# A change to a kernel

A Trainium2 kernel in raw Bass. Each change is traced through the code before it is run; then its result is given, and at the end why.

## The inputs

The reference program's inputs, by name, type and shape:

~~~text
x: float32 [4, 256, 128]
ctx_1024: float32 [4, 512, 128]
g_xattn: float32 [1]
g_ffn: float32 [1]
L0_xattn_Wq: float32 [1024, 128]
L0_xattn_bq: float32 [1024]
L0_xattn_Wk: float32 [1024, 128]
L0_xattn_bk: float32 [1024]
L0_xattn_Wv: float32 [1024, 128]
L0_xattn_bv: float32 [1024]
L0_xattn_Wo: float32 [128, 1024]
L0_xattn_bo: float32 [128]
L0_ffn_router_w: float32 [8, 128]
L0_ffn_w_gate: float32 [8, 128, 256]
L0_ffn_w_up: float32 [8, 128, 256]
L0_ffn_w_down: float32 [8, 256, 128]
L0_ffn_sw_gate: float32 [128, 256]
L0_ffn_sw_up: float32 [128, 256]
L0_ffn_sw_down: float32 [256, 128]
L0_ffn_gate_w: float32 [1, 128]
~~~

## The kernel

This version passes the check below. Parts that the changes do not touch are left out, as marked.

~~~python
from contextlib import ExitStack
import concourse.bass as bass
from concourse import mybir
P = 128
ALU = mybir.AluOpType
ACT = mybir.ActivationFunctionType
AX = mybir.AxisListType
F32 = mybir.dt.float32
F16 = mybir.dt.float16
BF16 = mybir.dt.bfloat16
ACT_SCALE = 4.0
W_SCALE = 16.0
PROJ_SCALE = ACT_SCALE * W_SCALE
ROW_SCALE = 2048.0
EPS = 1e-5
NEVER = 4.0
def flamingo_block(nc, xs, ctxT, small, wqkv, woT, bo, wffn, out):
    T, E = xs.shape
    HP = wqkv.shape[1]
    NB = 4
    L = T // NB
    S = ctxT.shape[1] // NB
    D = 64
    NT = T // P
    KT = S // P
    QT = L // P
    NE = wffn.shape[0]
    NR = NE - 1
    FT = 2
    UN = 2 * NB
    EXP_SCALE = 1.0 / (8.0 * PROJ_SCALE * PROJ_SCALE)
    HALF = T // 2
    assert E == P and L == 256 and S == 512 and T == 1024 and HP == 8 and NE == 9
    with ExitStack() as ctx:
        def sb(name, shape, dt):
            return ctx.enter_context(nc.sbuf_tensor(name, shape, dt))
        def sem(name):
            return ctx.enter_context(nc.semaphore(name))
# ... lines 39 to 41 left out
        xT_hi = sb("xT_hi", [P, T], F16)
        xT_lo = sb("xT_lo", [P, T], F16)
# ... lines 44 to 51 left out
        cols = sb("cols", [P, 2 + 3 * HP + NE], F32)
# ... lines 53 to 71 left out
        prob_sum = sb("prob_sum", [P, 4, L], F32)
# ... lines 73 to 90 left out
        sum_hi = sb("sum_hi", [P, 4, L], F16)
        sum_lo = sb("sum_lo", [P, 4, L], F16)
# ... lines 93 to 111 left out
        silu = probs[:, 0, :].rearrange("p (a b) -> p a b", a=2)
        hid = probs[:, 1, :].rearrange("p (a b) -> p a b", a=2)
        hid_hi = k_both[:, 0, :, :].rearrange("p a (f t) -> p a f t", f=FT)
        hid_lo = k_both[:, 1, :, :].rearrange("p a (f t) -> p a f t", f=FT)
        wf_hi = k_hi[:, 0:1536].rearrange("p (a b) -> p a b", a=2)
        wf_lo = k_lo[:, 0:1536].rearrange("p (a b) -> p a b", a=2)
        banks = [ctx.enter_context(nc.psum_tensor(f"bank{i}", [P, 512], F32)) for i in range(8)]
        near = [banks[0], banks[1]]
        score = [banks[2], banks[3]]
        outs = [banks[4], banks[5]]
# ... lines 122 to 133 left out
        GROUP = {(1, 0): 0, (1, 1): 1, (2, 0): 2, (2, 1): 3, (3, 0): 4, (3, 1): 5, (4, 0): 6, (5, 0): 7,
                 (6, 0): 8, (7, 0): 9}
        FIRST_ORDER = (2, 0, 3, 4, 5, 1, 6, 7, 8, 9)
        def loop_pairs(eng, body):
            body(0, 0, True, False)
            with eng.Fori(0, (HP - 2) // 2) as i:
                body(2 * i + 1, 1, False, False)
                body(2 * i + 2, 0, False, False)
            body(HP - 1, 1, False, True)
        def loop_experts(eng, body):
            body(0, 0, True, False)
            body(1, 1, False, False)
            with eng.Fori(0, (NE - 3) // 2) as i:
                body(2 * i + 2, 0, False, False)
                body(2 * i + 3, 1, False, False)
            body(NE - 1, 0, False, True)
        @block.sync
        def _(sp):
            xv = xs.rearrange("(t p) e -> p t e", p=P)
            def load_x(h):
                sp.dma_start(x_in[:, 4 * h:4 * h + 4, :], xv[:, 4 * h:4 * h + 4, :]).then_inc(s[f"x{h}_loaded"], 16)
            def load_ctx(n):
                sp.dma_start(ctx32[:, n * S:(n + 1) * S], ctxT[:, n * S:(n + 1) * S]).then_inc(s[f"ctx{n}_loaded"], 16)
# ... lines 157 to 168 left out
            for h in range(2):
                rows = slice(D * h, D * h + D)
                for half in (slice(0, D), slice(D, P)):
                    sp.dma_start(k_both[half, 0, h, 0:S], (k_hi if half.start == 0 else k_lo)[rows, 0:S]).then_inc(s[f"start_near{h}"], 16)
                    sp.dma_start(q_twice[half, 0, h, 0:HALF], q_hi[rows, 0:HALF]).then_inc(s[f"start_near{h}"], 16)
                sp.dma_start(k_row[0:D, 0, h, 0:S], k_hi[rows, 0:S]).then_inc(s[f"start_row{h}"], 16)
# ... lines 175 to 208 left out
            def load_expert(e, par):
                sp.wait_ge(s["wf_done"], 2 * e - 2)
                sp.dma_start(wf[:, par:par + 1, :], wffn[bass.ds(e, 1)].rearrange("e p f -> p e f")).then_inc(s[f"wf{par}_loaded"], 16)
# ... lines 212 to 216 left out
            for h in range(2):
                sp.wait_ge(s["summed"], 2 * NE - 1 + h)
                sp.dma_start(ov[:, 4 * h:4 * h + 4, :], x_mid[:, 4 * h:4 * h + 4, :]).then_inc(s["stored"], 16)
            sp.wait_ge(s["stored"], 32)
        @block.gpsimd
        def _(pool):
# ... lines 223 to 242 left out
            last.then_inc(s["consts"], 1)
            def low_sums(m, n):
                pool.wait_ge(s["sum_hi_done"], m + 1)
                slots = slice(n % 2 * 2, n % 2 * 2 + 2)
                pool.tensor_tensor(sum_lo[:, slots, :], prob_sum[:, slots, :], sum_hi[:, slots, :],
                                  ALU.subtract).then_inc(s["sum_lo_done"], 1)
            def low_o(m, hp, n):
                pool.wait_ge(s["oT_hi_done"], m + 1)
                pool.tensor_tensor(oT_lo[:, bass.ds(hp, 1), n * L:(n + 1) * L], o_norm[:, n % 2:n % 2 + 1, :],
                                   oT_hi[:, bass.ds(hp, 1), n * L:(n + 1) * L], ALU.subtract).then_inc(s["oT_done"], 1)
            def body(hp, par, first, last):
                for u in range(UN):
                    U, n, slot = hp * UN + u, u // 2, (u // 2) % 2 * 2 + u % 2
                    if u % 2 == 1 and (not first or n >= 1):
                        low_sums(4 * hp + n - 1, (n - 1) % 2)
                    if not first or u >= 1:
                        pool.wait_ge(s["sums_done"], U)
                    pool.wait_ge(s["probs_done"], 2 * U + 2)
                    pool.tensor_tensor(part_sum[:, :], probs[:, slot, 0:2 * L], probs[:, slot, 2 * L:4 * L],
                                       ALU.add).then_inc(s["sums_half"], 1)
                    pool.wait_ge(s["sums_half"], U + 1)
                    if u % 2 == 0 and (not first or n >= 2):
                        pool.wait_ge(s["sum_lo_done"], 4 * hp + n - 1)
                    pool.tensor_tensor(prob_sum[:, slot, :], part_sum[:, 0:L], part_sum[:, L:2 * L],
                                       ALU.add).then_inc(s["sums_done"], 1)
                    if u % 2 == 1:
                        if n >= 2:
                            low_o(4 * hp + n - 2, hp, n - 2)
                        elif not first:
                            low_o(4 * hp + n - 2, hp - 1, n + 2)
            loop_pairs(pool, body)
            low_sums(4 * HP - 1, 1)
            low_o(4 * HP - 2, HP - 1, 2)
            low_o(4 * HP - 1, HP - 1, 3)
            def expert(e, par, first, last):
                for c in range(4):
                    C, tc, ft = 4 * e + c, c // 2, c % 2
                    pool.wait_ge(s["hid_hi_done"], C + 1)
                    pool.tensor_tensor(hid_lo[:, par, ft, tc * 512:(tc + 1) * 512], hid[:, c % 2, :],
                                       hid_hi[:, par, ft, tc * 512:(tc + 1) * 512], ALU.subtract).then_inc(s["hid_lo_done"], 1)
            loop_experts(pool, expert)
        @block.scalar
        def _(act):
            act.dma_start(cols[:, :], small).then_inc(s["cols_loaded"], 16)
            act.wait_ge(s["cols_loaded"], 16)
            act.activation(tanh_g[:, :], g_col, ACT.Tanh).then_inc(s["tanh_done"], 1)
            act.preload_act_table_set("natural_log_exp_and_others")
            def split_w(hp, par):
                act.activation(w_hi[:, par:par + 1, :], w_qkv[:, bass.ds(hp, 1), :], ACT.Copy,
                               scale=W_SCALE).then_inc(s["w_hi_done"], 1)
            def rstd_guess(half, at):
                act.wait_ge(s["stats_done"], at + 1)
                act.activation(ln_var[:, 4 * half:4 * half + 4], mean_var[:, 4 * half:4 * half + 4, 1], ACT.Ln,
                               bias=eps_col[:, 0:1]).then_inc(s["ln_half"], 1)
                act.wait_ge(s["ln_half"], at + 1)
                act.activation(rstd0[:, 4 * half:4 * half + 4], ln_var[:, 4 * half:4 * half + 4], ACT.Exp,
                               scale=-0.5).then_inc(s["var_ready"], 1)
            def high_x(half, at):
                act.wait_ge(s["transposed"], at + 1)
                act.activation(xT_hi[:, half * HALF:(half + 1) * HALF], (outs if at < 2 else misc)[half][:, :],
                               ACT.Copy).then_inc(s["xT_hi_done"], 1)
            def high_ctx(n):
                act.wait_ge(s[f"ctx{n}_loaded"], 16)
                act.activation(ctx_hi[:, n * S:(n + 1) * S], ctx32[:, n * S:(n + 1) * S], ACT.Copy,
                               scale=ACT_SCALE).then_inc(s["ctx_hi_done"], 1)
            def evacuate(hp1, par1, j, g, first):
                act.wait_ge(s["projected"], 10 * hp1 + j + 1)
# ... lines 310 to 326 left out
            def place_shift(U, u, par, qt):
                act.wait_ge(s["shift_made"], 2 * U + qt + 1)
                at = u // 2 * L + qt * P
                act.activation(q_row[D:D + 1, par, u % 2, at:at + P], near[qt][D:D + 1, 0:P],
                               ACT.Copy).then_inc(s["shift_done"], 1)
            def reciprocal_guess(m, n, first=False):
                if not first:
                    act.wait_ge(s["psum_read"], m)
                act.wait_ge(s["pv_done"], m + 1)
                act.activation(ln_den[:, :], outs[n % 2][:, L:2 * L], ACT.Ln).then_inc(s["ln_done"], 1)
                act.wait_ge(s["ln_done"], m + 1)
                act.activation(rec_den[:, :], ln_den[:, :], ACT.Exp, scale=-1.0).then_inc(s["rec_done"], 1)
            def high_o(m, hp, n):
                act.wait_ge(s["div_done"], m + 1)
                act.activation(oT_hi[:, bass.ds(hp, 1), n * L:(n + 1) * L], o_norm[:, n % 2:n % 2 + 1, :],
                               ACT.Copy).then_inc(s["oT_hi_done"], 1)
# ... lines 343 to 359 left out
            evacuate(0, 0, 9, 9, True)
            def split_gate_up(e, par):
                act.wait_ge(s[f"wf{par}_loaded"], 8 * (e - par) + 16)
                act.activation(wf_hi[:, par, 0:512], wf[:, par, 0:512], ACT.Copy, scale=W_SCALE).then_inc(s["wf_hi_done"], 1)
            def split_down(par):
                act.activation(wf_hi[:, par, 512:768], wf[:, par, 512:768], ACT.Copy, scale=W_SCALE).then_inc(s["wf_hi_done"], 1)
            def high_sums(m, n):
                act.wait_ge(s["sums_done"], 2 * m + 2)
                slots = slice(n % 2 * 2, n % 2 * 2 + 2)
                act.activation(sum_hi[:, slots, :], prob_sum[:, slots, :], ACT.Copy).then_inc(s["sum_hi_done"], 1)
            def body(hp, par, first, last):
                for u in range(UN):
                    U, n, h = hp * UN + u, u // 2, u % 2
                    slot = n % 2 * 2 + h
                    if u == UN - 1 and first:
                        act.wait_ge(s["consts"], 7)
                    if u == 0 and not last:
                        if first:
                            act.wait_ge(s["w_rest_loaded"], 16)
                        split_w(hp + 1, 1 - par)
                    if first and u == 2:
                        act.wait_ge(s["wo_loaded"], 16)
                        act.activation(wo_hi[:, :, :], wo[:, :, :], ACT.Copy, scale=W_SCALE).then_inc(s["wo_hi_done"], 1)
                        act.activation(router_hi[:, :], router, ACT.Copy, scale=W_SCALE).then_inc(s["router_hi_done"], 1)
                    if last and u == 2:
                        act.wait_ge(s["k0_moved"], 32 * HP)
                        act.wait_ge(s["k1_moved"], 32 * HP)
                        act.wait_ge(s["row_moved"], 32 * HP)
                        split_gate_up(0, 0)
                        split_down(0)
                    for half in range(2):
                        if u < UN - 1:
                            place_shift(U + 1, u + 1, par, half)
                        elif not last:
                            place_shift(U + 1, 0, 1 - par, half)
                        act.wait_ge(s["scores_done"], 2 * U + half + 1)
                        if half == 0 and (not first or n >= 2):
                            act.wait_ge(s["values_done"], 4 * hp + n - 1)
                        act.activation(probs[:, slot, half * 512:(half + 1) * 512], score[half][:, :], ACT.Exp,
                                       scale=EXP_SCALE).then_inc(s["probs_done"], 1)
                        if not last and (u, half) in GROUP:
                            evacuate(hp + 1, 1 - par, GROUP[u, half], GROUP[u, half], False)
                        if (h, half) == (1, 0) and (not first or n >= 1):
                            high_sums(4 * hp + n - 1, (n - 1) % 2)
                        if not first or n >= 2:
                            if (h, half) == (0, 1):
                                reciprocal_guess(4 * hp + n - 2, n % 2, first and n == 2)
                        if (h, half) == (0, 0):
                            if n >= 3:
                                high_o(4 * hp + n - 3, hp, n - 3)
                            elif not first:
                                high_o(4 * hp + n - 3, hp - 1, n + 1)
            loop_pairs(act, body)
            reciprocal_guess(4 * HP - 2, 0)
            high_sums(4 * HP - 1, 1)
            high_o(4 * HP - 3, HP - 1, 1)
            high_o(4 * HP - 2, HP - 1, 2)
            reciprocal_guess(4 * HP - 1, 1)
            high_o(4 * HP - 1, HP - 1, 3)
            rstd_guess(0, 2)
            high_x(0, 2)
            rstd_guess(1, 3)
            act.preload_act_table_set("silu_and_others")
            def high_hidden(C, par, c):
                act.wait_ge(s["hid_done"], C + 1)
                act.activation(hid_hi[:, par, c % 2, (c // 2) * 512:(c // 2 + 1) * 512], hid[:, c % 2, :],
                               ACT.Copy).then_inc(s["hid_hi_done"], 1)
            def expert(e, par, first, last):
                for c in range(4):
                    C = 4 * e + c
                    act.wait_ge(s["gu_done"], C + 1)
                    if not first or c >= 2:
                        act.wait_ge(s["hid_done"], C - 1)
                    act.activation(silu[:, c % 2, :], score[c % 2][:, :], ACT.Silu, scale=1.0 / PROJ_SCALE).then_inc(s["silu_done"], 1)
                    if c == 0:
                        if not first:
                            high_hidden(C - 1, 1 - par, 3)
                        else:
                            high_x(1, 3)
                    else:
                        if c == 1 and not first:
                            act.wait_ge(s["down_done"], 2 * e - 2)
                        high_hidden(C - 1, par, c - 1)
                    if c == 1 and first:
                        act.wait_ge(s["route_exp"], 1)
                        act.activation(r_b[:, :, :], r_a[:, :, :], ACT.Exp).then_inc(s["route_act"], 1)
                        act.activation(gate_e[:, :], logits[:, :, NR], ACT.Exp, scale=-1.0).then_inc(s["route_act"], 1)
                        act.preload_act_table_set("silu_and_others")
                    if c == 1 and not last:
                        split_gate_up(e + 1, 1 - par)
                    if c == 3 and not last:
                        if not first:
                            act.wait_ge(s["down_done"], 2 * e)
                        split_down(1 - par)
            loop_experts(act, expert)
            high_hidden(4 * NE - 1, 0, 3)
        @block.vector
        def _(dve):
            dve.memset(eps_col[:, :], EPS)
            def layer_stats(src, tiles, at):
                for t in tiles:
                    dve.bn_stats(stats[:, t, :], src[:, t, :]).then_inc(s["stats_half"], 1)
# ... lines 462 to 465 left out
            def layer_norm(src, half, at):
                hs = slice(4 * half, 4 * half + 4)
                step = 3 * at
                dve.wait_ge(s["var_ready"], at + 1)
                dve.wait_ge(s["stats_done"], at + 1)
                dve.scalar_tensor_tensor(newton[:, hs], mean_var[:, hs, 1], EPS, rstd0[:, hs], ALU.add,
                                         ALU.mult).then_inc(s["rstd_done"], 1)
                dve.wait_ge(s["rstd_done"], step + 1)
                dve.scalar_tensor_tensor(newton2[:, hs], newton[:, hs], -0.5 * ACT_SCALE, rstd0[:, hs], ALU.mult,
                                         ALU.mult).then_inc(s["rstd_done"], 1)
                dve.wait_ge(s["rstd_done"], step + 2)
                dve.scalar_tensor_tensor(rstd[:, hs], newton2[:, hs], 1.5 * ACT_SCALE, rstd0[:, hs], ALU.add,
                                         ALU.mult).then_inc(s["rstd_done"], 1)
                dve.wait_ge(s["rstd_done"], step + 3)
                for t in range(4 * half, 4 * half + 4):
                    dve.tensor_scalar(x_norm[:, t, :], src[:, t, :], mean_var[:, t, 0:1], rstd[:, t:t + 1],
                                      ALU.subtract, ALU.mult).then_inc(s["normed"], 1)
            def low_x(half, at):
                dve.wait_ge(s["xT_hi_done"], at + 1)
                dve.tensor_tensor(xT_lo[:, half * HALF:(half + 1) * HALF], (outs if at < 2 else misc)[half][:, :],
                                  xT_hi[:, half * HALF:(half + 1) * HALF], ALU.subtract).then_inc(s["xT_done"], 1)
            def low_w(hp, par):
                dve.tensor_scalar(bias_pair[:, par:par + 1, :], bias_qk[:, bass.ds(hp, 1), :], PROJ_SCALE, None,
                                  ALU.mult).then_inc(s["bias_done"], 1)
                dve.wait_ge(s["w_hi_done"], hp + 1)
                dve.scalar_tensor_tensor(w_lo[:, par:par + 1, :], w_qkv[:, bass.ds(hp, 1), :], W_SCALE,
                                         w_hi[:, par:par + 1, :], ALU.mult, ALU.subtract).then_inc(s["w_done"], 1)
            def low_ctx(n):
                dve.wait_ge(s["ctx_hi_done"], n + 1)
                dve.scalar_tensor_tensor(ctx_lo[:, n * S:(n + 1) * S], ctx32[:, n * S:(n + 1) * S], ACT_SCALE,
                                         ctx_hi[:, n * S:(n + 1) * S], ALU.mult, ALU.subtract).then_inc(s["ctx_done"], 1)
            def low_part(hp1, par1, j, g):
                dve.wait_ge(s["hi_done"], 6 * hp1 + j + 1)
# ... lines 499 to 504 left out
                dve.scalar_tensor_tensor(lo[:, at:at + 512], misc[j % 2][:, :], b, hi[:, at:at + 512],
                                         ALU.add, ALU.subtract).then_inc(s["lo_done"], 1)
            def take_max(U, u, qt, first):
                dve.wait_ge(s["near_done"], 2 * U + qt + 1)
                if not first:
                    dve.wait_ge(s["shift_made"], 2 * U + qt - 3)
                dve.tensor_reduce(max_cols[:, u % 2, qt, D:D + 1], near[qt][:, :], AX.X, ALU.max).then_inc(s["max_done"], 1)
            def divide(m, n, first=False):
                if not first:
                    dve.wait_ge(s["div_done"], m)
                dve.wait_ge(s["rec_done"], m + 1)
                dve.tensor_tensor(den_rec[:, :], outs[n % 2][:, L:2 * L], rec_den[:, :], ALU.mult).then_inc(s["div_half"], 1)
                dve.tensor_tensor(o_rec[:, :], outs[n % 2][:, 0:L], rec_den[:, :], ALU.mult).then_inc(s["psum_read"], 1)
                dve.wait_ge(s["div_half"], m + 1)
                dve.wait_ge(s["psum_read"], m + 1)
                dve.scalar_tensor_tensor(o_norm[:, n % 2, :], den_rec[:, :], -2.0, o_rec[:, :], ALU.add,
                                         ALU.mult).then_inc(s["div_done"], 1)
            def low_gate_up(e, par):
                dve.wait_ge(s["wf_hi_done"], 2 * e + 1)
                dve.scalar_tensor_tensor(wf_lo[:, par, 0:512], wf[:, par, 0:512], W_SCALE, wf_hi[:, par, 0:512],
                                         ALU.mult, ALU.subtract).then_inc(s["wf_done"], 1)
            def low_down(e, par):
                dve.wait_ge(s["wf_hi_done"], 2 * e + 2)
                dve.scalar_tensor_tensor(wf_lo[:, par, 512:768], wf[:, par, 512:768], W_SCALE, wf_hi[:, par, 512:768],
                                         ALU.mult, ALU.subtract).then_inc(s["wf_done"], 1)
            dve.wait_ge(s["x0_loaded"], 16)
            layer_stats(x_in, range(0, 4), 0).then_inc(s["stats_done"], 1)
# ... lines 532 to 549 left out
            dve.scalar_tensor_tensor(bvw, wo[:, :, :], W_SCALE, bias_v.unsqueeze(2).broadcast_to([P, HP, P]),
                                     ALU.mult, ALU.mult).then_inc(s["bias_prod"], 1)
            dve.tensor_scalar(bo_row[:, :], bo_row[:, :], W_SCALE, None, ALU.mult).then_inc(s["bias_prod"], 1)
            dve.wait_ge(s["consts"], 4)
            for i in range(4):
                take_max(i // 2, i // 2, i % 2, True)
            dve.wait_ge(s["bias_sum"], 1)
            dve.tensor_scalar(bias_out[:, :], outs[0][:, 0:P], 1.0 / W_SCALE, None, ALU.mult).then_inc(s["bias_out_done"], 1)
            def body(hp, par, first, last):
                for u in range(UN):
                    U, n, h = hp * UN + u, u // 2, u % 2
                    if u == 0 and not last:
                        low_w(hp + 1, 1 - par)
                    if first and u == 1:
                        dve.wait_ge(s["tanh_done"], 1)
                        dve.wait_ge(s["bias_out_done"], 1)
                        dve.tensor_scalar(attn_gate[:, :], tanh_g[:, 0:1], -1.0 / (PROJ_SCALE * W_SCALE), None,
                                          ALU.mult).then_inc(s["gate_ready"], 1)
                        dve.scalar_tensor_tensor(x_mid[:, :, :], bias_out[:, :].unsqueeze(1).broadcast_to([P, NT, P]),
                                                 tanh_g[:, 0:1], x_in[:, :, :], ALU.mult, ALU.add).then_inc(s["mid_start"], 1)
                    if first and u == 4:
                        dve.wait_ge(s["wo_hi_done"], 1)
                        dve.scalar_tensor_tensor(wo_lo[:, :, :], wo[:, :, :], W_SCALE, wo_hi[:, :, :], ALU.mult,
                                                 ALU.subtract).then_inc(s["wo_done"], 1)
                        dve.wait_ge(s["router_hi_done"], 1)
                        dve.scalar_tensor_tensor(router_lo[:, :], router, W_SCALE, router_hi[:, :], ALU.mult,
                                                 ALU.subtract).then_inc(s["router_done"], 1)
                    if last and u == 4:
                        low_gate_up(0, 0)
                        low_down(0, 0)
                    for half in range(2):
                        if not (last and u >= UN - 2):
                            take_max(U + 2, u, half, False)
                        if not last and GROUP.get((u, half), 9) < 6:
                            low_part(hp + 1, 1 - par, GROUP[u, half], GROUP[u, half])
                        if (h, half) == (1, 0) and (not first or n >= 2):
                            if not first:
                                dve.wait_ge(s["oT_done"], 4 * hp + n - 3)
                            divide(4 * hp + n - 2, n % 2, first and n == 2)
            loop_pairs(dve, body)
            dve.wait_ge(s["oT_done"], 4 * HP - 3)
            divide(4 * HP - 2, 0)
            dve.wait_ge(s["oT_done"], 4 * HP - 2)
            divide(4 * HP - 1, 1)
            dve.wait_ge(s["gate_ready"], 1)
            dve.wait_ge(s["mid_start"], 1)
            def add_attention(quarter):
                qs = slice(2 * quarter, 2 * quarter + 2)
                dve.wait_ge(s["y_done"], quarter + 1)
                dve.scalar_tensor_tensor(x_mid[:, qs, :], banks[quarter][:, 0:2 * P].rearrange("p (a b) -> p a b", a=2), attn_gate[:, 0:1], x_mid[:, qs, :],
                                         ALU.mult, ALU.add).then_inc(s["attn_done"], 1)
                dve.wait_ge(s["attn_done"], quarter + 1)
                return layer_stats(x_mid, range(2 * quarter, 2 * quarter + 2), 8 + 2 * quarter)
            add_attention(0)
            add_attention(1).then_inc(s["stats_done"], 1)
            layer_norm(x_mid, 0, 2)
            add_attention(2)
            add_attention(3).then_inc(s["stats_done"], 1)
            low_x(0, 2)
            layer_norm(x_mid, 1, 3)
            count = [0]
            def link(ins):
                count[0] += 1
                ins.then_inc(s["route"], 1)
                dve.wait_ge(s["route"], count[0])
            def over_experts(col):
                return col[:, :].unsqueeze(2).broadcast_to([P, NT, NR])
            order = order_e[:, :].unsqueeze(1).broadcast_to([P, NT, NR])
            def route_logits():
                dve.wait_ge(s["logits_done"], 1)
                link(dve.tensor_scalar(logits[:, :, :], banks[0][:, 0:16 * NT].rearrange("p (t e) -> p t e", e=16)[:, :, 0:NE],
                                       1.0 / PROJ_SCALE, None, ALU.mult))
                link(dve.tensor_reduce(r_m[:, :], logits[:, :, 0:NR], AX.X, ALU.max))
                dve.tensor_tensor(r_a[:, :, :], logits[:, :, 0:NR], over_experts(r_m), ALU.subtract).then_inc(s["route_exp"], 1)
            def route_softmax():
                dve.wait_ge(s["route_act"], 2)
                link(dve.tensor_reduce(r_s[:, :], r_b[:, :, :], AX.X, ALU.add))
                link(dve.reciprocal(r_m[:, :], r_s[:, :]))
                link(dve.tensor_tensor(prob_e[:, :, :], r_b[:, :, :], over_experts(r_m), ALU.mult))
            def pick(dst, src):
                link(dve.tensor_reduce(r_m[:, :], src[:, :, :], AX.X, ALU.max))
                link(dve.tensor_tensor(r_a[:, :, :], src[:, :, :], over_experts(r_m), ALU.is_ge))
                link(dve.tensor_tensor(r_b[:, :, :], r_a[:, :, :], order, ALU.mult))
                link(dve.tensor_reduce(r_s[:, :], r_b[:, :, :], AX.X, ALU.max))
                link(dve.tensor_tensor(dst[:, :, :], r_b[:, :, :], over_experts(r_s), ALU.is_equal))
            def route_first():
                dve.wait_ge(s["consts"], 9)
                pick(first_e, prob_e)
                link(dve.scalar_tensor_tensor(r_c[:, :, :], first_e[:, :, :], -NEVER, prob_e[:, :, :], ALU.mult, ALU.add))
            def route_second():
                pick(r_a, r_c)
                link(dve.tensor_tensor(r_b[:, :, :], r_a[:, :, :], first_e[:, :, :], ALU.add))
                link(dve.tensor_tensor(mix[:, :, 0:NR], r_b[:, :, :], prob_e[:, :, :], ALU.mult))
            def route_gate():
                link(dve.tensor_scalar(r_s[:, :], gate_e[:, :], 1.0, None, ALU.add))
                link(dve.reciprocal(mix[:, :, NR], r_s[:, :]))
                dve.tensor_scalar(mix[:, :, :], mix[:, :, :], tanh_g[:, 1:2], 1.0 / (PROJ_SCALE * W_SCALE), ALU.mult,
                                  ALU.mult).then_inc(s["mix_done"], 1)
            def combine(at, e, yb):
                dve.wait_ge(s["down_done"], at + 1)
                for t in range(4):
                    last = dve.scalar_tensor_tensor(x_mid[:, 4 * yb + t, :], misc[yb][:, t * P:(t + 1) * P],
                                                    mix[:, 4 * yb + t, bass.ds(e, 1)], x_mid[:, 4 * yb + t, :],
                                                    ALU.mult, ALU.add)
                last.then_inc(s["summed"], 1)
            def expert(e, par, first, last):
                second = isinstance(e, int) and e == 1
                for c in range(4):
                    C = 4 * e + c
                    dve.wait_ge(s["silu_done"], C + 1)
                    if not first or c >= 2:
                        dve.wait_ge(s["hid_lo_done"], C - 1)
                    dve.tensor_tensor(hid[:, c % 2, :], outs[c % 2][:, :], silu[:, c % 2, :], ALU.mult).then_inc(s["hid_done"], 1)
                    if first and c == 0:
                        low_x(1, 3)
                    if first and c == 1:
                        route_logits()
                    if not first and c >= 2:
                        if second and c == 2:
                            dve.wait_ge(s["mix_done"], 1)
                        combine(2 * e - 2 + c - 2, e - 1, c - 2)
                    if c == 1 and not last:
                        low_gate_up(e + 1, 1 - par)
                    if first and c == 2:
                        route_softmax()
                    if c == 3 and not last:
                        low_down(e + 1, 1 - par)
                    if first and c == 3:
                        route_first()
                    if second and c == 0:
                        route_second()
                    if second and c == 1:
                        route_gate()
            loop_experts(dve, expert)
            combine(2 * NE - 2, NE - 1, 0)
            combine(2 * NE - 1, NE - 1, 1)
        @block.tensor
        def _(pe):
            def three(out_ap, lhs_hi, lhs_lo, rhs_hi, rhs_lo, start=True, stop=True):
                pe.matmul(out_ap, lhs_hi, rhs_hi, start=start, stop=False)
                pe.matmul(out_ap, lhs_hi, rhs_lo, start=False, stop=False)
                return pe.matmul(out_ap, lhs_lo, rhs_hi, start=False, stop=stop)
            def turn_x(half, at):
                for j in range(4):
                    pe.wait_ge(s["normed"], 4 * at + j + 1)
                    last = pe.transpose((outs if at < 2 else misc)[half][:, j * P:(j + 1) * P], x_norm[:, 4 * half + j, :], ident[:, :])
                last.then_inc(s["transposed"], 1)
# ... lines 697 to 720 left out
            def near_scores(u, par, qt):
                n, h = u // 2, u % 2
                cols = slice(n * L + qt * P, n * L + (qt + 1) * P)
                pe.matmul(near[qt][:, :], q_twice[:, par, h, cols], k_both[:, par, h, n * S:(n + 1) * S],
                          start=True, stop=True).then_inc(s["near_done"], 1)
            def turn_max(U, u, qt):
                pe.wait_ge(s["max_done"], 2 * U + qt + 1)
                pe.matmul(near[qt][:, 0:P], max_cols[:, u % 2, qt, :], neg_ident[:, :], start=True,
                          stop=True).then_inc(s["shift_made"], 1)
            def scores(U, u, par, half):
                n, h = u // 2, u % 2
# ... lines 732 to 739 left out
                last.then_inc(s["scores_done"], 1)
            def weigh_values(m, n, vpar, kt, guard):
                bank = outs[n % 2]
                if kt == 0:
                    pe.wait_ge(s["probs_done"], 4 * m + 4)
                    pe.wait_ge(s["v_done"], m + 1)
                    if guard:
                        pe.wait_ge(s["psum_read"], m - 1)
                for h in range(2):
                    last = pe.matmul(bank[D * h:D * h + D, 0:L], v_sb[:, vpar, n * KT + kt, D * h:D * h + D],
                                     probs[:, n % 2 * 2 + h, kt * L:(kt + 1) * L], start=(kt == 0), stop=(kt == 3))
                if kt == 3:
                    last.then_inc(s["values_done"], 1)
            def sum_probs(m, n):
                bank = outs[n % 2]
                pe.wait_ge(s["sum_hi_done"], m + 1)
                for h in range(2):
                    pe.matmul(bank[D * h:D * h + D, L:2 * L], ones16[:, :], sum_hi[:, n % 2 * 2 + h, :],
                              start=True, stop=False)
                pe.wait_ge(s["sum_lo_done"], m + 1)
                for h in range(2):
                    last = pe.matmul(bank[D * h:D * h + D, L:2 * L], ones16[:, :], sum_lo[:, n % 2 * 2 + h, :],
                                     start=False, stop=True)
                last.then_inc(s["pv_done"], 1)
            pe.wait_ge(s["consts"], 1)
            project(0, 0, 0, FIRST_ORDER[0], True)
            turn_x(0, 0)
            pe.wait_ge(s["xT_done"], 1)
            project(0, 0, 1, FIRST_ORDER[1], True)
            turn_x(1, 1)
            for j in range(2, 8):
                if FIRST_ORDER[j] == 1:
                    pe.wait_ge(s["xT_done"], 2)
                project(0, 0, j, FIRST_ORDER[j], True)
            pe.wait_ge(s["consts"], 6)
            pe.wait_ge(s["bias_prod"], 2)
            for hp in range(HP):
                pe.matmul(outs[0][:, 0:P], ones[:, :], bvw[:, hp, :], start=(hp == 0), stop=False)
            pe.matmul(outs[0][:, 0:P], ones[0:1, :], bo_row[:, :], start=False, stop=True).then_inc(s["bias_sum"], 1)
            project(0, 0, 8, FIRST_ORDER[8], True)
            pe.wait_ge(s["start_near0"], 64)
# ... lines 781 to 789 left out
            def body(hp, par, first, last):
                for u in range(UN):
                    U, n, h = hp * UN + u, u // 2, u % 2
                    for half in range(2):
                        if half == 0:
                            pe.wait_ge(s["shift_done"], 2 * U + 2)
                        if not first or u >= 1:
                            pe.wait_ge(s["probs_done"], 2 * U + half - 1)
                        if half == 0 and (u == 0 and not first or first and u == 2):
                            pe.wait_ge(s["row_moved"], 32 * hp + 32)
                        if first and u < 2 and half == 0:
                            pe.wait_ge(s[f"start_row{u}"], 32)
                        scores(U, u, par, half)
                        if not last and (u, half) in GROUP:
                            project(hp + 1, 1 - par, GROUP[u, half], GROUP[u, half], False)
                        if n >= 1:
                            if first and n == 1 and (h, half) == (0, 0):
                                pe.wait_ge(s["bias_out_done"], 1)
                            weigh_values(4 * hp + n - 1, n - 1, par, 2 * h + half, not first or n >= 3)
                        elif not first:
                            weigh_values(4 * hp + n - 1, NB - 1, 1 - par, 2 * h + half, True)
                        if (h, half) == (0, 1) and (not first or n >= 2):
                            sum_probs(4 * hp + n - 2, n % 2)
                        if not (last and u >= UN - 2):
                            pe.wait_ge(s["shift_done"], 2 * U + half + 3)
                            if u == UN - 2 and half == 0:
                                if first:
                                    pe.wait_ge(s["consts"], 8)
                                pe.wait_ge(s["q_moved"], 96 * hp + 192)
                                pe.wait_ge(s["k0_moved"], 32 * hp + 64)
                            if u == UN - 1 and half == 0:
                                pe.wait_ge(s["k1_moved"], 32 * hp + 64)
                            if first and half == 0:
                                if u < 2:
                                    pe.wait_ge(s[f"k{u}_moved"], 32)
                                if u == 2:
                                    pe.wait_ge(s["q_moved"], 96)
                            near_scores((u + 2) % UN, par if u < UN - 2 else 1 - par, half)
                        if half == 0:
                            if not (last and u == UN - 1):
                                turn_max(U + 1, (u + 1) % UN, 1)
                        elif not (last and u >= UN - 2):
                            turn_max(U + 2, (u + 2) % UN, 0)
            loop_pairs(pe, body)
            for kt in range(KT):
                weigh_values(4 * HP - 1, NB - 1, 1, kt, True)
                if kt == 0:
                    sum_probs(4 * HP - 2, 0)
            def project_out(t):
                pe.wait_ge(s["oT_done"], 4 * (HP - 1) + t // QT + 1)
                cols = slice(t * P, (t + 1) * P)
                for hp in range(HP):
                    last = three(banks[t // 2][:, (t % 2) * P:(t % 2 + 1) * P], oT_hi[:, hp, cols], oT_lo[:, hp, cols],
                                 wo_hi[:, hp, :], wo_lo[:, hp, :], start=(hp == 0), stop=(hp == HP - 1))
                if t % 2 == 1:
                    last.then_inc(s["y_done"], 1)
            pe.wait_ge(s["wo_done"], 1)
            project_out(0)
            sum_probs(4 * HP - 1, 1)
            for t in range(1, NT):
                project_out(t)
            turn_x(0, 2)
            def make_logits():
                pe.wait_ge(s["router_done"], 1)
                pe.wait_ge(s["attn_done"], 1)
                for t in range(NT):
                    if t == NT // 2:
                        pe.wait_ge(s["xT_done"], 4)
                    cols = slice(t * P, (t + 1) * P)
                    last = three(near[0][:, 16 * t:16 * t + NE], xT_hi[:, cols], xT_lo[:, cols], router_hi[:, :], router_lo[:, :])
                last.then_inc(s["logits_done"], 1)
            def gate_up(e, C, c, par, first):
                tc, ft = c // 2, c % 2
                if c == 0:
                    pe.wait_ge(s["wf_done"], 2 * e + 1)
                    if first:
                        pe.wait_ge(s["xT_done"], 3)
                if not first or c >= 2:
                    pe.wait_ge(s["hid_done"], C - 1)
                cols = slice(tc * 512, (tc + 1) * 512)
                g = slice(ft * P, (ft + 1) * P)
                u = slice((FT + ft) * P, (FT + ft + 1) * P)
                three(score[c % 2][:, :], wf_hi[:, par, g], wf_lo[:, par, g], xT_hi[:, cols], xT_lo[:, cols])
                three(outs[c % 2][:, :], wf_hi[:, par, u], wf_lo[:, par, u], xT_hi[:, cols],
                      xT_lo[:, cols]).then_inc(s["gu_done"], 1)
            def down(e, par, yb, first):
                if yb == 0:
                    pe.wait_ge(s["wf_done"], 2 * e + 2)
                pe.wait_ge(s["hid_lo_done"], 4 * e + 2 * yb + 2)
                if not first:
                    pe.wait_ge(s["summed"], 2 * e - 1 + yb)
                for t in range(4):
                    cols = slice((4 * yb + t) * P, (4 * yb + t + 1) * P)
                    for ft in range(FT):
                        d = slice((2 * FT + ft) * P, (2 * FT + ft + 1) * P)
                        last = three(misc[yb][:, t * P:(t + 1) * P], hid_hi[:, par, ft, cols], hid_lo[:, par, ft, cols],
                                     wf_hi[:, par, d], wf_lo[:, par, d], start=(ft == 0), stop=(ft == FT - 1))
                last.then_inc(s["down_done"], 1)
            def expert(e, par, first, last):
                second = not first and isinstance(e, int) and e == 1
                for c in range(4):
                    gate_up(e, 4 * e + c, c, par, first)
                    if c == 1 and first:
                        turn_x(1, 3)
                        make_logits()
                    if c in (1, 2) and not first:
                        down(e - 1, 1 - par, c - 1, second)
            loop_experts(pe, expert)
            down(NE - 1, 0, 0, False)
            down(NE - 1, 0, 1, False)
def kernel(x, ctx_1024, g_xattn, g_ffn, L0_xattn_Wq, L0_xattn_bq, L0_xattn_Wk, L0_xattn_bk, L0_xattn_Wv,
           L0_xattn_bv, L0_xattn_Wo, L0_xattn_bo, L0_ffn_router_w, L0_ffn_w_gate, L0_ffn_w_up, L0_ffn_w_down,
           L0_ffn_sw_gate, L0_ffn_sw_up, L0_ffn_sw_down, L0_ffn_gate_w):
    import numpy as np
    import concourse.bacc as bacc
    from concourse import mybir as mb
    from concourse.bass_utils import run_bass_kernel_spmd
    a = np.asarray
    x, c = a(x), a(ctx_1024)
    B, Lq, Em = x.shape
    pairs = L0_xattn_Wq.shape[0] // 128
    gate = np.concatenate([a(L0_ffn_w_gate), a(L0_ffn_sw_gate)[None]])
    up = np.concatenate([a(L0_ffn_w_up), a(L0_ffn_sw_up)[None]])
    down = np.concatenate([a(L0_ffn_w_down), a(L0_ffn_sw_down)[None]])
    n_e, F, _ = down.shape
    down = down.reshape(n_e, F // 128, 128, Em).transpose(0, 2, 1, 3).reshape(n_e, 128, -1)
    wqkv = np.stack([a(w).reshape(pairs, 128, Em).transpose(2, 0, 1) for w in (L0_xattn_Wq, L0_xattn_Wk, L0_xattn_Wv)], axis=2)
    data = {
        "xs": x.reshape(B * Lq, Em),
        "ctxT": c.reshape(-1, Em).T,
        "small": np.concatenate([
            np.broadcast_to(a(g_xattn).reshape(1, 1), (128, 1)), np.broadcast_to(a(g_ffn).reshape(1, 1), (128, 1)),
            np.stack([a(L0_xattn_bq).reshape(pairs, 128).T, a(L0_xattn_bk).reshape(pairs, 128).T], axis=2).reshape(128, -1),
            a(L0_xattn_bv).reshape(pairs, 128).T, np.concatenate([a(L0_ffn_router_w), a(L0_ffn_gate_w)]).T], axis=1),
        "wqkv": wqkv.reshape(Em, pairs, 3 * 128),
        "woT": a(L0_xattn_Wo).T,
        "bo": a(L0_xattn_bo).reshape(1, Em),
        "wffn": np.concatenate([gate, up, down], axis=2),
    }
    nc = bacc.Bacc("TRN2", target_bir_lowering=False, num_devices=1)
    arrays, args = {}, {}
    for name, value in data.items():
        value = np.ascontiguousarray(value)
        arrays[name] = value
        args[name] = nc.dram_tensor(name, value.shape, mb.dt.from_np(value.dtype), kind="ExternalInput").ap()
    y = nc.dram_tensor("y", (B * Lq, Em), mb.dt.float32, kind="ExternalOutput").ap()
    flamingo_block(nc, out=y, **args)
    result = run_bass_kernel_spmd(nc, [arrays], core_ids=[0])
    return result.results[0]["y"].reshape(B, Lq, Em)
~~~

## The check

Each version is built for the chip and then run in the instruction-level simulator with its race detector on. The run must end, and the outputs must be finite and agree with the reference within bounds. A version can fail by a data race, a semaphore race, a deadlock, NaN or inf, wrong values, a read of memory that it has not written, or a refusal by the build. The simulator fills memory that was never written with NaN and refuses most reads of bytes that still belong to an earlier tile. The race detector takes semaphore waits and drains, with what follows from them, as order. Queue order serves between TensorE's matmuls and transposes, except in the row-tile case below; on another engine it does not order a compute instruction's write after an earlier compute instruction's read, whatever the distance. It also counts as data races, when nothing orders them, two engines on one PSUM bank and 32-partition quadrant, reads included; two matmuls from different row tiles of one tiling mode into one bank and quadrant; and two Pool instructions in which different Q7 cores both read or both write the same 16 partitions, the cores being counted from each operand's start partition. A wait on an engine's compute instruction covers its earlier compute instructions. Most reads of SBUF or PSUM bytes last written under another tensor's name are refused, padding included.

## Change 1, to the kernel above

~~~diff
--- before.py
+++ after.py
@@ -140,6 +140,9 @@
                 body(2 * i + 1, 1, False, False)
                 body(2 * i + 2, 0, False, False)
             body(HP - 1, 1, False, True)
+        GU_BANKS = ((banks[2], banks[4]), (banks[3], banks[5]), (banks[0], banks[1]))
+        GU_SLOT = ((0, 1, 2, 1), (0, 2, 1, 2))
+        GU_BACK = (4, 3, 3, 2)
         def loop_experts(eng, body):
             body(0, 0, True, False)
             body(1, 1, False, False)
@@ -271,7 +274,6 @@
                         elif not first:
                             low_o(4 * hp + n - 2, hp - 1, n + 2)
             loop_pairs(pool, body)
-            low_sums(4 * HP - 1, 1)
             low_o(4 * HP - 2, HP - 1, 2)
             low_o(4 * HP - 1, HP - 1, 3)
             def expert(e, par, first, last):
@@ -385,8 +387,9 @@
                         act.wait_ge(s["k0_moved"], 32 * HP)
                         act.wait_ge(s["k1_moved"], 32 * HP)
                         act.wait_ge(s["row_moved"], 32 * HP)
-                        split_gate_up(0, 0)
-                        split_down(0)
+                        for e in range(2):
+                            split_gate_up(e, e)
+                            split_down(e)
                     for half in range(2):
                         if u < UN - 1:
                             place_shift(U + 1, u + 1, par, half)
@@ -410,9 +413,9 @@
                             elif not first:
                                 high_o(4 * hp + n - 3, hp - 1, n + 1)
             loop_pairs(act, body)
+            high_o(4 * HP - 3, HP - 1, 1)
             reciprocal_guess(4 * HP - 2, 0)
             high_sums(4 * HP - 1, 1)
-            high_o(4 * HP - 3, HP - 1, 1)
             high_o(4 * HP - 2, HP - 1, 2)
             reciprocal_guess(4 * HP - 1, 1)
             high_o(4 * HP - 1, HP - 1, 3)
@@ -430,7 +433,7 @@
                     act.wait_ge(s["gu_done"], C + 1)
                     if not first or c >= 2:
                         act.wait_ge(s["hid_done"], C - 1)
-                    act.activation(silu[:, c % 2, :], score[c % 2][:, :], ACT.Silu, scale=1.0 / PROJ_SCALE).then_inc(s["silu_done"], 1)
+                    act.activation(silu[:, c % 2, :], GU_BANKS[GU_SLOT[par][c]][0][:, :], ACT.Silu, scale=1.0 / PROJ_SCALE).then_inc(s["silu_done"], 1)
                     if c == 0:
                         if not first:
                             high_hidden(C - 1, 1 - par, 3)
@@ -445,11 +448,10 @@
                         act.activation(r_b[:, :, :], r_a[:, :, :], ACT.Exp).then_inc(s["route_act"], 1)
                         act.activation(gate_e[:, :], logits[:, :, NR], ACT.Exp, scale=-1.0).then_inc(s["route_act"], 1)
                         act.preload_act_table_set("silu_and_others")
-                    if c == 1 and not last:
+                    if c == 1 and not first and not last:
                         split_gate_up(e + 1, 1 - par)
-                    if c == 3 and not last:
-                        if not first:
-                            act.wait_ge(s["down_done"], 2 * e)
+                    if c == 3 and not first and not last:
+                        act.wait_ge(s["down_done"], 2 * e)
                         split_down(1 - par)
             loop_experts(act, expert)
             high_hidden(4 * NE - 1, 0, 3)
@@ -575,8 +577,9 @@
                         dve.scalar_tensor_tensor(router_lo[:, :], router, W_SCALE, router_hi[:, :], ALU.mult,
                                                  ALU.subtract).then_inc(s["router_done"], 1)
                     if last and u == 4:
-                        low_gate_up(0, 0)
-                        low_down(0, 0)
+                        for e in range(2):
+                            low_gate_up(e, e)
+                            low_down(e, e)
                     for half in range(2):
                         if not (last and u >= UN - 2):
                             take_max(U + 2, u, half, False)
@@ -589,6 +592,9 @@
             loop_pairs(dve, body)
             dve.wait_ge(s["oT_done"], 4 * HP - 3)
             divide(4 * HP - 2, 0)
+            dve.wait_ge(s["sum_hi_done"], 4 * HP)
+            dve.tensor_tensor(sum_lo[:, 2:4, :], prob_sum[:, 2:4, :], sum_hi[:, 2:4, :],
+                              ALU.subtract).then_inc(s["sum_lo_done"], 1)
             dve.wait_ge(s["oT_done"], 4 * HP - 2)
             divide(4 * HP - 1, 1)
             dve.wait_ge(s["gate_ready"], 1)
@@ -604,8 +610,8 @@
             add_attention(1).then_inc(s["stats_done"], 1)
             layer_norm(x_mid, 0, 2)
             add_attention(2)
+            low_x(0, 2)
             add_attention(3).then_inc(s["stats_done"], 1)
-            low_x(0, 2)
             layer_norm(x_mid, 1, 3)
             count = [0]
             def link(ins):
@@ -616,7 +622,7 @@
                 return col[:, :].unsqueeze(2).broadcast_to([P, NT, NR])
             order = order_e[:, :].unsqueeze(1).broadcast_to([P, NT, NR])
             def route_logits():
-                dve.wait_ge(s["logits_done"], 1)
+                dve.wait_ge(s["logits_done"], 2)
                 link(dve.tensor_scalar(logits[:, :, :], banks[0][:, 0:16 * NT].rearrange("p (t e) -> p t e", e=16)[:, :, 0:NE],
                                        1.0 / PROJ_SCALE, None, ALU.mult))
                 link(dve.tensor_reduce(r_m[:, :], logits[:, :, 0:NR], AX.X, ALU.max))
@@ -659,20 +665,21 @@
                     dve.wait_ge(s["silu_done"], C + 1)
                     if not first or c >= 2:
                         dve.wait_ge(s["hid_lo_done"], C - 1)
-                    dve.tensor_tensor(hid[:, c % 2, :], outs[c % 2][:, :], silu[:, c % 2, :], ALU.mult).then_inc(s["hid_done"], 1)
+                    dve.tensor_tensor(hid[:, c % 2, :], GU_BANKS[GU_SLOT[par][c]][1][:, :], silu[:, c % 2, :],
+                                      ALU.mult).then_inc(s["hid_done"], 1)
                     if first and c == 0:
                         low_x(1, 3)
                     if first and c == 1:
                         route_logits()
-                    if not first and c >= 2:
+                    if not first and not last and c >= 2:
                         if second and c == 2:
                             dve.wait_ge(s["mix_done"], 1)
                         combine(2 * e - 2 + c - 2, e - 1, c - 2)
-                    if c == 1 and not last:
+                    if c == 1 and not first and not last:
                         low_gate_up(e + 1, 1 - par)
                     if first and c == 2:
                         route_softmax()
-                    if c == 3 and not last:
+                    if c == 3 and not first and not last:
                         low_down(e + 1, 1 - par)
                     if first and c == 3:
                         route_first()
@@ -681,6 +688,8 @@
                     if second and c == 1:
                         route_gate()
             loop_experts(dve, expert)
+            combine(2 * NE - 4, NE - 2, 0)
+            combine(2 * NE - 3, NE - 2, 1)
             combine(2 * NE - 2, NE - 1, 0)
             combine(2 * NE - 1, NE - 1, 1)
         @block.tensor
@@ -831,10 +840,6 @@
                         elif not (last and u >= UN - 2):
                             turn_max(U + 2, (u + 2) % UN, 0)
             loop_pairs(pe, body)
-            for kt in range(KT):
-                weigh_values(4 * HP - 1, NB - 1, 1, kt, True)
-                if kt == 0:
-                    sum_probs(4 * HP - 2, 0)
             def project_out(t):
                 pe.wait_ge(s["oT_done"], 4 * (HP - 1) + t // QT + 1)
                 cols = slice(t * P, (t + 1) * P)
@@ -845,16 +850,23 @@
                     last.then_inc(s["y_done"], 1)
             pe.wait_ge(s["wo_done"], 1)
             project_out(0)
+            project_out(1)
+            sum_probs(4 * HP - 2, 0)
+            for kt in range(KT):
+                weigh_values(4 * HP - 1, NB - 1, 1, kt, True)
+            project_out(2)
             sum_probs(4 * HP - 1, 1)
-            for t in range(1, NT):
+            for t in range(3, NT - 1):
                 project_out(t)
             turn_x(0, 2)
-            def make_logits():
-                pe.wait_ge(s["router_done"], 1)
-                pe.wait_ge(s["attn_done"], 1)
-                for t in range(NT):
-                    if t == NT // 2:
-                        pe.wait_ge(s["xT_done"], 4)
+            project_out(NT - 1)
+            def make_logits(half):
+                if half == 0:
+                    pe.wait_ge(s["router_done"], 1)
+                    pe.wait_ge(s["attn_done"], 1)
+                else:
+                    pe.wait_ge(s["xT_done"], 4)
+                for t in range(4 * half, 4 * half + 4):
                     cols = slice(t * P, (t + 1) * P)
                     last = three(near[0][:, 16 * t:16 * t + NE], xT_hi[:, cols], xT_lo[:, cols], router_hi[:, :], router_lo[:, :])
                 last.then_inc(s["logits_done"], 1)
@@ -864,13 +876,16 @@
                     pe.wait_ge(s["wf_done"], 2 * e + 1)
                     if first:
                         pe.wait_ge(s["xT_done"], 3)
-                if not first or c >= 2:
-                    pe.wait_ge(s["hid_done"], C - 1)
+                if not first or c >= GU_BACK[c]:
+                    pe.wait_ge(s["hid_done"], C - GU_BACK[c] + 1)
+                if first and c == 2:
+                    pe.wait_ge(s["route"], 1)
+                gate_bank, up_bank = GU_BANKS[GU_SLOT[par][c]]
                 cols = slice(tc * 512, (tc + 1) * 512)
                 g = slice(ft * P, (ft + 1) * P)
                 u = slice((FT + ft) * P, (FT + ft + 1) * P)
-                three(score[c % 2][:, :], wf_hi[:, par, g], wf_lo[:, par, g], xT_hi[:, cols], xT_lo[:, cols])
-                three(outs[c % 2][:, :], wf_hi[:, par, u], wf_lo[:, par, u], xT_hi[:, cols],
+                three(gate_bank[:, :], wf_hi[:, par, g], wf_lo[:, par, g], xT_hi[:, cols], xT_lo[:, cols])
+                three(up_bank[:, :], wf_hi[:, par, u], wf_lo[:, par, u], xT_hi[:, cols],
                       xT_lo[:, cols]).then_inc(s["gu_done"], 1)
             def down(e, par, yb, first):
                 if yb == 0:
@@ -890,11 +905,14 @@
                 for c in range(4):
                     gate_up(e, 4 * e + c, c, par, first)
                     if c == 1 and first:
+                        make_logits(0)
                         turn_x(1, 3)
-                        make_logits()
-                    if c in (1, 2) and not first:
+                        make_logits(1)
+                    if c in (1, 2) and not first and not last:
                         down(e - 1, 1 - par, c - 1, second)
             loop_experts(pe, expert)
+            down(NE - 2, 1, 0, False)
+            down(NE - 2, 1, 1, False)
             down(NE - 1, 0, 0, False)
             down(NE - 1, 0, 1, False)
 def kernel(x, ctx_1024, g_xattn, g_ffn, L0_xattn_Wq, L0_xattn_bq, L0_xattn_Wk, L0_xattn_bk, L0_xattn_Wv,
~~~

### Trace

1. The diff, in order.
   - New tables `GU_BANKS`, `GU_SLOT` and `GU_BACK`: three gate/up bank pairs, (2,4), (3,5) and (0,1).
   - Pool drops `low_sums(31, 1)`. DVE gains that subtraction after `divide(30)`.
   - Act and DVE split the weights of experts 0 and 1 in the last pair at u==2/u==4. The splits inside expert 0 go away.
   - Act moves `high_o(29)` ahead of `reciprocal_guess(30)`.
   - Silu and the hid product read the `GU_BANKS` pairs.
   - DVE moves `low_x(0, 2)` ahead of `add_attention(3)`.
   - `logits_done` now reaches 2. `make_logits` takes a half.
   - The combines and downs of expert 7 move behind the expert loop.
   - PE tail: `project_out(0)` and `(1)`, `sum_probs(30)`, values of 31, `project_out(2)`, `sum_probs(31)`, then 3..6, `turn_x(0, 2)`, 7.
   - `gate_up` gets new waits on `hid_done` and `route`.

2. Does the slot table agree with `GU_BACK`? For C=0..3 the slots are 0,1,2,1; for C=4..7 they are 0,2,1,2; for C=8..11 they are 0,1,2,1. Last uses: C=4 after 0 (4 back), 5 after 2 (3), 6 after 3 (3), 7 after 5 (2), 8 after 4 (4), 9 after 6 (3), 10 after 7 (3), 11 after 9 (2). `wait_ge(hid_done, C - GU_BACK[c] + 1)` asks for exactly the previous user. At expert 8, C=32 waits for 29. The hid product follows `silu_done`, so both banks of a pair have been read. Steady reuse holds.

3. What guards the first use of each pair in expert 0?
   - c==3 waits `hid_done` 2 for slot 1.
   - c==2 writes banks 0 and 1. Bank 0 held the logits, and `route` 1 follows their read. Bank 1 was read by `add_attention(1)`, which precedes `low_x(0, 2)` in the DVE's program. The Act chain for the third transform and `xT_done` 3 follow it.
   - c==0 writes banks 2 and 4. Bank 2 held output tiles 4 and 5, read by `add_attention(2)`. That call stays ahead of `low_x(0, 2)`, and PE waits `xT_done` 3.
   - c==1 writes banks 3 and 5. The condition `c >= GU_BACK[c]` is 1 >= 3, false, and neither the c==0 nor the c==2 wait applies. This call adds no wait.

4. Who last used bank 3? `project_out(t)` writes `banks[t // 2]`, so t=6 and 7 write bank 3, and `y_done` becomes 4. `add_attention(3)` waits `y_done` 4 and reads `banks[3][:, 0:2 * P]`. PE must not overwrite bank 3 before that read ends. Which later signal does PE receive from DVE?
   - Before `gate_up(0, 0, 0)` it waits `wf_done` 1, incremented in the last pair, and `xT_done` 3, incremented by `low_x(0, 2)`.
   - The DVE's order is now `layer_norm(x_mid, 0, 2)`, `add_attention(2)`, `low_x(0, 2)`, `add_attention(3)`. The third `xT_done` comes before the bank 3 read.
   - `turn_x(0, 2)` waits `normed` 9..12 from the first layer norm, earlier still.
   - `turn_x(1, 3)`, whose `normed` 13..16 does follow `add_attention(3)`, stands after `gate_up` with c==1.

5. Could another engine carry the order? Before c==1, PE waits on nothing from Act for this stage; `xT_done` carries only Act's `high_x(0, 2)`, which depends on `turn_x(0, 2)`, issued before `project_out(7)`. No chain leads from the bank 3 read to the c==1 matmul. Before the change, `low_x(0, 2)` stood behind `add_attention(3)`, so `xT_done` 3 covered it.

6. Can the accesses really meet? After `project_out(7)`, PE runs six 512-column matmuls for c==0 and then starts c==1 with `start=True` in bank 3. DVE is released by `y_done` 4 at about the time c==0 begins, unless it is still behind. The overlap depends on timing, but the missing order does not. The Trainium skill's PSUM page says the hardware does not arbitrate two engines on one bank and quadrant, and asks for a semaphore guard by bank. The checker's detector takes only waits as order.

7. Is the moved sum safe? DVE waits `sum_hi_done` 32, and Act's `high_sums(31)` waited `sums_done` 64, so `prob_sum` slots 2 and 3 are complete. The old `sum_lo` readers, `sum_probs(29)`, precede `pv_done` 31, which precedes `rec_done` 31 and thus `divide(30)`. `sum_lo_done` now has two incrementers. DVE's 32nd comes after PE passed its wait for 31, through `pv_done` and `rec_done`. Pool's last wait, for 30, precedes the sums that high_sums needs. No semaphore race appears.

8. Does the PE tail deadlock? `project_out(0)` and `(1)` need `oT_done` 29, made in the Pool loop. `sum_probs(30)` needs `sum_lo_done` 31, also from the loop. `project_out(2)` needs `oT_done` 30: `divide(29)` is in the DVE loop and `high_o(29)` now heads Act's tail. `sum_probs(31)` needs 32, available after `rec_done` 31, which needs only `sum_probs(30)`. No cycle closes.

9. Early weights: `wf_hi_done` counts 1..4 in the order gu0, down0, gu1, down1, matching 2e+1 and 2e+2. Slot 1 is `k_hi[:, 768:1536]`, behind the same k and row move waits. `split_gate_up(1, 1)` wants `wf1_loaded` 16. The DMA order is partly left out. Expert 1 at c==1 rewrites the gate/up columns of slot 0 after `gu_done` 6, past expert 0's gate/up reads.

10. Deferred downs: `down(7, 1, 0)` waits `summed` 13, given by expert 7's combine of expert 6. `down(8, 0, 0)` waits 15, given by the first added combine. Act in expert 8 waits `down_done` 14, reached in expert 7. The in-place `x_mid` updates are chained by `summed` and `down_done`. The final `summed` is 18, as sync expects.

11. Weighing: the other moves close with named waits. The bank 3 overwrite by `gate_up` c==1 of expert 0 against `add_attention(3)`'s read has no ordering on any schedule. The forecast is a data race on PSUM bank 3, reported before any wrong value would count.

Verdict before the run: it fails with a data race (chance of passing: 4 in 100).

### Result

The version failed with a data race.

~~~text
PsumBankConflict: PSUM bank conflict (core 0): PE WRITE(bank3) and the earlier DVE READ(bank3) both use PSUM bank 3, partitions 0-31, and nothing orders them: the earlier instruction is DVE instruction #361 and engine PE is only synchronized with DVE instructions through #360.
Prior Instruction I-2637 : DVE TensorScalarPtr wait:S[y_done]>=4 out=[dt.float32@x_mid_set+768:[[1024, 128], [1, 256]]] in=[dt.float32@bank3_set:[[512, 128], [1, 256]], dt.float32@attn_gate_set:[[1, 128], [1, 1]], dt.float32@x_mid_set+768:[[1024, 128], [1, 256]]] op0=AluOpType.mult reverse0=False op1=AluOpType.add reverse1=False apply_transpose=False is_tensor_scalar_addr=False is_scalar_tensor_tensor=True is_tensor_tensor_scan=False negate_second_output=False  update:S[attn_done]++1
Current Instruction I-4802 :  PE Matmult out=[dt.float32@bank3_set:[[512, 128], [1, 512]]] in=[dt.float16@xT_hi_set:[[1024, 128], [1, 512]], dt.float16@k_hi_set+128:[[2048, 128], [1, 128]]] start_tensor_calc=True stop_tensor_calc=False tile_size=(128, 128) tile_position=(0, 0) 
~~~

## Trying a fix

Steps 3 to 5 found this. The earlier DVE READ(bank3), waiting S[y_done]>=4, is add_attention(3), instruction #361; PE is synchronized only through #360. The 512-column PE WRITE(bank3) is gate_up c==1 of expert 0. A repair can give that write a wait on #361; attn_done 4 names it, keeping the early low_x(0, 2).

~~~diff
--- before.py
+++ after.py
@@ -879,4 +879,6 @@
                 if not first or c >= GU_BACK[c]:
                     pe.wait_ge(s["hid_done"], C - GU_BACK[c] + 1)
+                if first and c == 1:
+                    pe.wait_ge(s["attn_done"], 4)
                 if first and c == 2:
                     pe.wait_ge(s["route"], 1)
~~~

The fourth attn_done increment sits on the bank 3 read, so the matmul follows it. DVE needs y_done 4 and xT_hi_done 3 for that, both fed by PE work issued earlier, so no cycle closes. Banks 0, 1, 2, 4 and 5 have covering waits. The remaining risk is a second fault hidden by this one, above all in the early split of expert 1, whose DMA order is partly left out. Chance of passing: 86 in 100.

The patched version passed the check.

The run confirms that a wait for `attn_done` 4 gives the bank 3 overwrite its order, and that the check finds nothing further; the patched version was not run on a chip. The patch cures the fault, because the bank 3 read itself makes that increment. It gives up one overlap: expert 0's c==1 matmuls can no longer start before that read ends. Every part of the change stays.

## Why change 1 failed

The deciding rule is that two engines on one PSUM bank and quadrant need an order between them, reads included. It comes from the check and from the Trainium skill's PSUM page. That page says the hardware does not arbitrate, so an overlap on a chip could corrupt the attention sum or raise `PSUM_COLLISION` (not run). Before the change, `low_x(0, 2)` followed `add_attention(3)`, so `xT_done` 3 protected the same overwrite.

The trace in hindsight. The forecast was right. Steps 3 to 5 decided it, and they hold.

Step 6 is too narrow where it says that the detector "takes only waits as order". The detector also takes drains, and queue order between TensorE instructions outside row tiles. None of these orders the DVE's read before the PE's write here, so the finding stands.

Step 8 is false in one phrase: `rec_done` 31 "needs only `sum_probs(30)`". `reciprocal_guess(30)` waits `psum_read` 30 as well as `pv_done` 31, and the 32nd `sum_lo_done` also needs `sum_hi_done` 32. `divide(29)` and `high_sums(31)` supply these, so its finding of no cycle stands.

Step 9 rests partly on left-out DMA lines. The patched version keeps the moved sum, early weights and deferred downs and passes, which settles those doubts for this check.

To carry over. When an instruction whose semaphore another engine waits on is moved ahead of a PSUM access on its own engine, recheck that other engine's later accesses to the same bank and quadrant. The old wait by itself no longer covers the access, so another wait must, and a reuse guard skipped on the first trip does not.
